# A change to a kernel

A Trainium2 kernel in raw Bass. Each change is traced through the code before it is run; then its result is given, and at the end why.

## The inputs

From the reference program:

~~~python
kernel_name = 'mk_seq_postln_d1_jaxref_r8_ee95e3'
~~~

The reference program's inputs, by name, type and shape:

~~~text
L0_attn_x: float32 [32, 256, 128]
L0_attn_ln_l_g: float32 [128]
L0_attn_ln_l_b: float32 [128]
L0_attn_ln_g_g: float32 [128]
L0_attn_ln_g_b: float32 [128]
L0_attn_wl_in: float32 [384, 128]
L0_attn_bl_in: float32 [384]
L0_attn_wl_out: float32 [128, 128]
L0_attn_bl_out: float32 [128]
L0_attn_wg_in: float32 [384, 128]
L0_attn_bg_in: float32 [384]
L0_attn_wg_out: float32 [128, 128]
L0_attn_bg_out: float32 [128]
L0_ffn_Wg: float32 [128, 8]
L0_ffn_W1: float32 [8, 128, 512]
L0_ffn_b1: float32 [8, 512]
L0_ffn_W2: float32 [8, 512, 128]
L0_ffn_b2: float32 [8, 128]
~~~

## The kernel

This version passes the check below. Parts that the changes do not touch are left out, as marked.

~~~python
from contextlib import ExitStack
import concourse.bass as bass
from concourse import mybir
F32 = mybir.dt.float32
BF16 = mybir.dt.bfloat16
U32 = mybir.dt.uint32
ALU = mybir.AluOpType
ACT = mybir.ActivationFunctionType
AX = mybir.AxisListType.X
P = 128
B, S, D = 32, 256, 128
T = B * S
NH, DH = 16, 8
SCALE = DH ** -0.5
LW = 32
EPS = 1e-5
PAIR = 2 * S
LPAIR = B * LW // PAIR
NPAIR = LPAIR + T // PAIR
LU = 2 * LPAIR
U = LU + B
AHEAD = 2
# ... lines 23 to 27 left out
NBLK = S // LW
STACKS = 4
MAXROW = MASKROW + NBLK
# ... lines 31 to 47 left out
        self.sem, self.steps, self.base, self.k = sem, steps, 0, 0
# ... lines 49 to 64 left out
def upto(p, h=1):
    return p + 2 if p > 0 else h + 1 if p == 0 else 0
def batch(u):
    return u - LU
def build(nc, x, wqkv, bqk, bv_row, ln_cols, wo, bo_row, wg, w1, b1, w2, b2,
          eye_in, tri_in, blockq_in, blockk_in, tokid_in, slot_in, prio_in, out):
    ctx = ExitStack()
    with ctx:
# ... lines 73 to 81 left out
        stack = nc.dram_tensor("stack", [U, 2, P, TERMS, S], BF16, kind="Internal").ap()
# ... lines 83 to 89 left out
def layer(nc, ctx, c, x, needed_first, needed_later, needed_last, blockq_in, blockk_in, stack, x_local, routed, out,
# ... lines 91 to 95 left out
    def sem(name):
        return ctx.enter_context(nc.semaphore(name))
# ... lines 98 to 111 left out
    block_q = sb("block_q", [NBLK, S])
    block_k = sb("block_k", [NBLK, S])
    block_qb = sb("block_qb", [NBLK, S], BF16)
    block_kb = sb("block_kb", [NBLK, S], BF16)
    nomask = sb("nomask", [NBLK, 1, S], BF16)
    qs = sb("qs", [P, STACKS, NH // 2, S], BF16)
    ks = sb("ks", [P, STACKS, NH // 2, S], BF16)
    vp = sb("vp", [P, 6, 2, NH, 32])
    prob = sb("prob", [P, 8, 2 * 2 * S])
    mx = sb("mx", [P, 2, 2, NH])
# ... lines 122 to 124 left out
    oT = sb("oT", [P, 2 * S])
    rden = sb("rden", [P, 4, 8])
    oN = sb("oN", [P, 2, D])
    turned_T = sb("turned_T", [P, 2 * S])
    xr = sb("xr", [P, 2, 2, D])
    y = sb("y", [P, 2, 2, D])
    stats = sb("stats", [P, 2, 6])
    mv = sb("mv", [P, 2, 2])
    veps = sb("veps", [P, 2, 2])
    rstd = sb("rstd", [P, 2, 2])
    scale2 = sb("scale2", [P, 2])
    row = sb("row", [P, 3, 2, ROW])
    o1 = sb("o1", [P, 2, D])
    lmax = sb("lmax", [P, 2])
    shifted = sb("shifted", [P, 2, E])
    gexp = sb("gexp", [P, 2, E])
    gsum = sb("gsum", [P, 2])
    pri = sb("pri", [P, 2, E])
    pmax = sb("pmax", [P, 2])
    mask = sb("mask", [P, 2, E], BF16)
    count = sb("count", [P, 3, E])
    loc = sb("loc", [P, 2, 2, E])
    beyond = sb("beyond", [P, 2, E])
    place = sb("place", [P, 2, E])
    locslot = sb("locslot", [P, 2, E])
    slot = sb("slot", [P, 3, 2], U32)
    ps_b = ps("ps_b", [P, 2, 2 * S])
    ps_a = ps("ps_a", [P, 3, 2 * S])
    ps_o = ps("ps_o", [P, 2 * S])
    ps_m = ps("ps_m", [P, 2 * S])
    ps_f = ps("ps_f", [P, PAIR])
    ps_m_bf = ps_m[:].bitcast(BF16)
    first_loaded = sem("first_loaded")
    later_loaded = sem("later_loaded")
    last_loaded = sem("last_loaded")
    stacks_cleared = sem("stacks_cleared")
    v_cleared = sem("v_cleared")
# ... lines 162 to 168 stand in the diff
    routing_set = sem("routing_set")
    bv_is_turned = sem("bv_is_turned")
    bv_col_ready = sem("bv_col_ready")
    bv_projected = sem("bv_projected")
    bo_ready = sem("bo_ready")
    x_loaded = [sem(f"x_loaded{b}") for b in range(3)]
    fstats_taken = sem("fstats_taken")
    fmv_ready = sem("fmv_ready")
    fvar_ready = sem("fvar_ready")
    frstd_ready = sem("frstd_ready")
    xh_ready = sem("xh_ready")
    xT_ready = sem("xT_ready")
    xg_ready = sem("xg_ready")
    projected_q = sem("projected_q")
    projected_k = sem("projected_k")
    projected_v = sem("projected_v")
    part0_q = sem("part0_q")
    part0_k = sem("part0_k")
    rest_q = sem("rest_q")
    rest_k = sem("rest_k")
    part1_ready = sem("part1_ready")
    part2_ready = sem("part2_ready")
    v_placed = sem("v_placed")
    stack_stored = [sem(f"stack_stored{b}") for b in range(4)]
    stack_loaded = [sem(f"stack_loaded{b}") for b in range(STACKS)]
    xr_loaded = [sem("xr_loaded0"), sem("xr_loaded1")]
    routed_cleared = sem("routed_cleared")
    max_scores = sem("max_scores")
    max_done = sem("max_done")
    max_split = sem("max_split")
    max_turned = sem("max_turned")
    mT_ready = sem("mT_ready")
    max_rows = [sem("max_rows0"), sem("max_rows1")]
    scores = sem("scores")
    exp_done = sem("exp_done")
    pv_done = sem("pv_done")
    oT_ready = sem("oT_ready")
# ... lines 206 to 247 left out
    def first_pair(s):
        return s // 2 + AHEAD if s % 2 == 0 and s // 2 + AHEAD < NPAIR else None
    def second_pair(s):
        return s // 2 + AHEAD if s % 2 == 1 and s // 2 + AHEAD < NPAIR else None
    def banks(p, h=None):
        if p == 0 and h == 1:
            return dict(x=ps_o[:, S:2 * S], q=ps_a[:, 0, S:2 * S], k=ps_a[:, 1, S:2 * S])
        if p == 0 and h == 0:
            return dict(x=ps_f[:, 0:S], q=ps_b[:, 0, 0:S], k=ps_b[:, 1, 0:S])
        if p < AHEAD:
            return dict(x=ps_f[:], q=ps_b[:, 0], k=ps_b[:, 1], v=ps_a[:, 2])
        return dict(x=ps_f[:], q=ps_f[:], k=ps_f[:], v=ps_f[:])
    def columns(h):
        return slice(0, PAIR) if h is None else slice(h * S, (h + 1) * S)
    def part_of(p, slot, h=None):
        first = 12 * (p % 2)
        if h is not None:
            return part[:, first + 6 * h + slot]
        return part[:, first:first + 12].rearrange("p (h t) n -> p h t n", h=2)[:, :, slot]
    def by_unit(ap, h=None):
        return ap if h is not None else ap.rearrange("p (h n) -> p h n", h=2)
    @block.sync
    def _(sp):
        def load_x(p):
            b = p % 3
            wait(sp, xh_ready, upto(p - 3))
            if kind(p):
                for t in range(4):
                    n = 4 * (4 * p + t)
                    sp.dma_start(xt[:, b, t], x[n:n + 4, 0:LW, :]).then_inc(x_loaded[b], 16)
            else:
                sp.dma_start(xt[:, b], rows(x_t, 4 * (p - LPAIR), 4).rearrange("t p d -> p t d")).then_inc(x_loaded[b], 16)
        def store_stack(u):
            p, h = u // 2, u % 2
            sp.wait_ge(part2_ready, upto(p, h))
            first = 12 * (p % 2) + 6 * h
            for t0, n, apart in ((0, 3, 3), (3, 2, 4), (5, 1, 5)):
                src = part[:, first:first + 2 * apart].rearrange("p (s t) n -> p s t n", s=2)[:, :, 0:n]
                sp.dma_start(stack[u, :, :, t0:t0 + n, :].rearrange("s c t n -> c s (t n)"),
                             src.rearrange("p s t n -> p s (t n)")).then_inc(stack_stored[u % 4], 16)
        def place_mask(b0, n):
            sp.wait_ge(stacks_cleared, 2)
            sp.wait_ge(mask_cast, 2)
            for e in range(2):
# ... lines 292 to 298 stand in the diff
            sp.wait_ge(stack_stored[u % 4], 48 * (u // 4 + 1))
            if u < STACKS:
                sp.wait_ge(stacks_cleared, 2)
            if LU <= u < LU + STACKS:
                for e in range(2):
                    at = HALF * e + MASKROW
                    sp.dma_start(qs[at:at + NBLK, b],
                                 nomask[:].to_broadcast([NBLK, NH // 2, S])).then_inc(stack_loaded[b], 16)
            for s, dst in enumerate((qs, ks)):
                src = stack[u, s].rearrange("(g e d) t n -> e (d t) g n", e=2, d=DH)
                for e in range(2):
                    sp.dma_start(dst[HALF * e:HALF * e + STACK, b], src[e]).then_inc(stack_loaded[b], 16)
        def load_xr(u):
            h = u % 2
            wait(sp, y_ready, u - 1)
            if is_local(u):
                for t in range(2):
                    sp.dma_start(xr[:, h, t], x[8 * u + 4 * t:8 * u + 4 * t + 4, 0:LW, :]).then_inc(xr_loaded[h], 16)
                return
            if u == LU:
                sp.wait_ge(y_stored[0], 32)
            if u == LU + 3:
                sp.wait_ge(y_stored[0], 64)
                sp.wait_ge(y_stored[1], 64)
            at = batch(u)
            sp.dma_start(xr[0:LW, h, 0], x_local[at]).then_inc(xr_loaded[h], 16)
            sp.dma_start(xr[LW:P, h, 0], x[at, LW:P, :]).then_inc(xr_loaded[h], 16)
            sp.dma_start(xr[:, h, 1], x[at, P:S, :]).then_inc(xr_loaded[h], 16)
        def place_max(u, half):
            sp.wait_ge(mT_ready, 2 * u + half + 1)
            for e in range(2):
                at = HALF * e + MAXROW
                sp.dma_start(qs[at:at + 3, u % STACKS, 4 * half:4 * half + 4, :],
                             mT[12 * e:12 * e + 12, half, :]).then_inc(max_rows[half], 16)
        def store_y(u):
            sp.wait_ge(y_ready, u + 1)
            for t in range(2):
                sp.dma_start(x_local[8 * u + 4 * t:8 * u + 4 * t + 4],
                             y[:, u % 2, t]).then_inc(y_stored[u % 2], 16)
        def clear_routed(k):
            sp.wait_ge(constants_set, 1)
            sp.dma_start(rows(routed, k * (T // 8), T // 8).rearrange("(p t) r -> p (t r)", p=P),
                         c["empty"][:].rearrange("p t r -> p (t r)")).then_inc(routed_cleared, 16)
        def store_o1(u):
            g = batch(u)
            sp.wait_ge(o1_ready, g + 1)
            sp.dma_start(rows(out, g, 1).rearrange("o (t p) d -> p (o t) d", p=P), o1[:]).then_inc(o1_stored, 16)
        def step(u):
            p = first_pair(u)
            if there(u):
                place_max(u, 1)
            if u % 2 == 0 and 2 < u + 2 < U:
                load_stack(u + 2)
            if u == 0:
                load_stack(3)
            if routes(u - 3):
                store_o1(u - 3)
            if there(u):
                load_xr(u)
            if there(u - 2) and is_local(u - 2):
                store_y(u - 2)
            if there(u + 1):
                place_max(u + 1, 0)
            if u % 2 == 0 and 3 < u + 3 < U:
                load_stack(u + 3)
            if p is not None and p + 2 < NPAIR:
                load_x(p + 2)
            if u % 2 == 1 and u + 3 < U:
                store_stack(u + 3)
                store_stack(u + 4)
            if LU - 1 <= u < LU + 4:
                clear_routed(2 * (u - LU) + 1 if u > LU - 1 else 0)
            if LU <= u < LU + 3:
                clear_routed(2 * (u - LU) + 2)
            if u == LU + 8:
                tail.first_weights(sp)
# ... lines 375 to 393 stand in the diff
    @block.tensor
    def _(pe):
        def turn_first(half):
            pe.wait_ge(xh_ready, upto(0, half))
            for t in range(2):
                last = nc.tensor.transpose(banks(0, half)["x"][:, t * P:(t + 1) * P], xh[:, 0, 2 * half + t], c["ident"][:])
            last.then_inc(xT_ready, 1)
        def project_first(half):
            pe.wait_ge(xg_ready, upto(0, half))
            cols = columns(half)
            nc.tensor.matmul(banks(0, half)["q"], c["wqkv"][:, kind(0), 0:D], xg[:, cols],
                             start=True, stop=True).then_inc(projected_q, 1)
            nc.tensor.matmul(banks(0, half)["k"], c["wqkv"][:, kind(0), D:2 * D], xg[:, cols],
                             start=True, stop=True).then_inc(projected_k, 1)
        def turn_x(p, half):
            if half == 0:
                pe.wait_ge(xh_ready, upto(p))
                pe.wait_ge(xg_ready, upto(min(p, AHEAD) - 1))
                if p > AHEAD:
                    pe.wait_ge(v_placed, p)
            for t in (2 * half, 2 * half + 1):
                last = nc.tensor.transpose(banks(p)["x"][:, t * P:(t + 1) * P], xh[:, p % 2, t], c["ident"][:])
            if half == 1:
                last.then_inc(xT_ready, 1)
        def project_in(p, what, half):
            if half == 0:
                pe.wait_ge(xg_ready, upto(p))
                if what == "q" and p < AHEAD:
                    pe.wait_ge(rest_q, upto(p - 1))
                if what == "k":
                    pe.wait_ge(rest_k if p < AHEAD else rest_q, upto(p - 1) if p < AHEAD else upto(p))
                if what == "v":
                    wait(pe, v_placed if p < AHEAD else rest_k, p if p < AHEAD else upto(p))
            bank = banks(p)[what]
            w = c["wqkv"][:, kind(p)]
            if what == "v":
                for t in (2 * half, 2 * half + 1):
                    last = nc.tensor.matmul(bank[:, t * D:(t + 1) * D], xg[:, t * P:(t + 1) * P], w[:, 2 * D:3 * D],
                                            start=True, stop=True)
                if half == 1:
                    last.then_inc(projected_v, 1)
            elif what == "q":
                last = nc.tensor.matmul(bank[:, half * S:(half + 1) * S], w[:, 0:D], xg[:, half * S:(half + 1) * S],
                                        start=True, stop=True)
                if half == 1:
                    last.then_inc(projected_q, 1)
            else:
                last = nc.tensor.matmul(bank[:, half * S:(half + 1) * S], w[:, D:2 * D], xg[:, half * S:(half + 1) * S],
                                        start=True, stop=True)
                if half == 1:
                    last.then_inc(projected_k, 1)
        def turn_bv():
            pe.wait_ge(bv_ordered, 1)
            for k in range(2):
                last = nc.tensor.transpose(ps_m[:, k * D:(k + 1) * D], bv_turned[:, k], c["ident"][:])
            last.then_inc(bv_is_turned, 1)
        def project_bv():
            pe.wait_ge(bv_col_ready, 1)
            pe.wait_ge(later_loaded, 16 * len(needed_later))
            for k in range(2):
                last = nc.tensor.matmul(ps_m[:, k * D:(k + 1) * D], bv_col[:, k * D:(k + 1) * D], c["wo"][:, k],
                                        start=True, stop=True)
            last.then_inc(bv_projected, 1)
        def max_pass(u, hp, e, qt):
            b = u % STACKS
            if hp == 0 and e == 0 and qt == 0:
# ... lines 460 to 468 stand in the diff
                if n == 0:
                    pe.wait_ge(rest_k, upto(0))
                if n == 2:
                    pe.wait_ge(v_placed, AHEAD)
            keys = slice(qt * P, (qt + 1) * P) if is_local(u) else slice(0, S)
            half = slice(HALF * e, HALF * e + KMAX)
            ins = nc.tensor.matmul(ps_a[:, n % 3, qt * S:qt * S + keys.stop - keys.start],
                                   qs[half, b, hp, qt * P:(qt + 1) * P],
                                   ks[half, b, hp, keys], start=True, stop=True)
            if qt == 1:
                ins.then_inc(max_scores, 1)
        def exp_pass(u, hp, e, kt):
            if kt == 0:
                if e == 1 and hp % 4 == 0:
                    pe.wait_ge(max_rows[hp // 4], 32 * (u + 1))
                if e == 1 and u == 0 and hp == 0:
                    pe.wait_ge(rest_k, upto(AHEAD - 1))
                wait(pe, exp_done, 16 * u + 2 * hp - e)
            n = P if is_local(u) else S
            queries = slice(kt * P, (kt + 1) * P) if is_local(u) else slice(0, S)
            half = slice(HALF * e, HALF * e + KEXP)
            ins = nc.tensor.matmul(ps_b[:, 1 - e, kt * n:(kt + 1) * n],
                                   ks[half, u % STACKS, hp, kt * P:(kt + 1) * P],
                                   qs[half, u % STACKS, hp, queries], start=True, stop=True)
            if kt == 1:
                ins.then_inc(scores, 1)
        def score_half(u, hp, e):
            n = 8 * u + hp + LEAD
            for t in range(2):
                if there(u):
                    exp_pass(u, hp, 1 - e, t)
                if there(n // 8):
                    max_pass(n // 8, n % 8, e, t)
        def p_v(u, q, kt):
            if q == 0 and kt == 0:
                wait(pe, oT_ready, u)
                pe.wait_ge(v_placed, u // 2 + 1)
# ... lines 506 to 563 left out
        def fill(u, hp):
            first, second = first_pair(u), second_pair(u)
# ... lines 566 to 574 left out
            if hp == 1:
# ... lines 576 to 583 left out
                if first is not None:
                    turn_x(first, 0)
                    turn_x(first, 1)
            if hp == 2:
                if second is not None:
# ... lines 589 to 596 left out
            if hp == 3:
# ... lines 598 to 605 left out
                if first is not None:
                    project_in(first, "q", 0)
            if hp == 4:
# ... lines 609 to 614 left out
                if there(u - 1):
                    turn_oN(u - 1)
                if routes(u - 2):
                    turn_x1(u - 2)
                if first is not None:
                    project_in(first, "q", 1)
            if hp == 5:
                if there(u):
                    p_v(u, 1, 0)
                if routes(u - 2):
                    logits(u - 2)
                if there(u - 1):
                    project(u - 1)
            if hp == 6 and there(u):
                p_v(u, 1, 1)
                p_v(u, 2, 0)
            if hp == 7:
                if there(u):
                    p_v(u, 2, 1)
                if first is not None:
                    project_in(first, "k", 0)
                    project_in(first, "k", 1)
        pe.wait_ge(first_loaded, 16 * len(needed_first))
        turn_first(0)
        turn_first(1)
        pe.wait_ge(scaled, 1)
        project_first(0)
        project_first(1)
        project_in(0, "v", 0)
        project_in(0, "v", 1)
        for p in range(1, AHEAD):
            for half in range(2):
                turn_x(p, half)
            for what in "qkv":
                for half in range(2):
                    project_in(p, what, half)
        for n in range(LEAD):
# ... lines 652 to 660 stand in the diff
                turn_max(0, 0)
        for u in range(U + 3):
            for hp in range(8):
                score_half(u, hp, 0)
                score_half(u, hp, 1)
                fill(u, hp)
        pe.wait_ge(exp_done, 16 * U)
        pe.wait_ge(max_done, 16 * U)
        pe.wait_ge(oT_ready, U)
        pe.wait_ge(v_placed, NPAIR)
        tail.tensor(pe)
    @block.scalar
    def _(act):
        def scale_shift(p, h=None):
            act.wait_ge(xT_ready, upto(p, 1 if h is None else h))
            wait(act, projected_v, p)
            k = 2 * kind(p)
            nc.scalar.activation(xg[:, columns(h)], banks(p, h)["x"], ACT.Identity, scale=c["ln"][:, k:k + 1],
                                 bias=c["ln"][:, k + 1:k + 2]).then_inc(xg_ready, 1)
        def first_part_q(p, h=None):
            act.wait_ge(projected_q, upto(p, 1 if h is None else h))
            wait(act, stack_stored[(2 * p) % 4], 48 * (p // 2))
            wait(act, stack_stored[(2 * p + 1) % 4], 48 * (p // 2))
            nc.scalar.activation(part_of(p, 0, h), by_unit(banks(p, h)["q"], h), ACT.Identity,
                                 bias=bq_scaled[:, kind(p):kind(p) + 1]).then_inc(part0_q, 1)
        def first_part_k(p, h=None):
            act.wait_ge(projected_k, upto(p, 1 if h is None else h))
            nc.scalar.activation(part_of(p, 5, h), by_unit(banks(p, h)["k"], h), ACT.Identity,
                                 bias=c["bqk"][:, kind(p), 1:2]).then_inc(part0_k, 1)
        def second_part(p, h=None):
            act.wait_ge(rest_q, upto(p, 1 if h is None else h))
            act.wait_ge(rest_k, upto(p, 1 if h is None else h))
            first = 12 * (p % 2)
            halves = slice(0, 2) if h is None else slice(h, h + 1)
            nc.scalar.copy(part[:, first:first + 12].rearrange("p (h s t) n -> p s h t n", h=2, s=2)[:, :, halves, 1],
                           rest[:].rearrange("p s (h n) -> p s h n", h=2)[:, :, halves]).then_inc(part1_ready, 1)
        def place_v(p, h):
            act.wait_ge(projected_v, p + 1)
            wait(act, v_cleared, 3)
            if p >= AHEAD:
                wait(act, pv_done, 4 * (2 * p + h - 5))
            src = banks(p)["v"][:, 2 * h * D:2 * (h + 1) * D].rearrange("p (k u g j d) -> p (k u) g j d", k=2, u=2, g=2, j=4)
            dst = vp[:, (2 * p + h) % 6].rearrange("p k (u g j) w -> p (k u) g j w", g=2, j=4)
            for g in range(2):
                last = nc.scalar.copy(dst[:, :, g, :, 16 * g:16 * g + DH], src[:, :, g])
# ... lines 706 to 725 left out
        def copy_turned(u):
            first, end = (0 if there(u - 1) else S), (2 * S if routes(u - 2) else S)
# ... lines 728 to 733 left out
            nc.scalar.copy(turned_T[:, first:end], ps_m[:, first:end]).then_inc(turned_copied, 1)
# ... lines 735 to 757 left out
        def step(u):
            first, second = first_pair(u), second_pair(u)
# ... lines 760 to 762 left out
            if second is not None:
# ... lines 764 to 772 left out
            if first is not None:
                scale_shift(first)
            if second is not None:
# ... lines 776 to 780 left out
            if second is not None:
# ... lines 782 to 792 left out
            if first is not None:
                first_part_q(first)
            if second is not None:
# ... lines 796 to 807 left out
        for name, src in needed_first.items():
            act.dma_start(c[name][:], src).then_inc(first_loaded, 16)
# ... lines 810 to 812 left out
        for name, src in needed_later.items():
            act.dma_start(c[name][:], src).then_inc(later_loaded, 16)
# ... lines 815 to 826 left out
        for p in range(1, AHEAD):
# ... lines 828 to 839 left out
    def _(dve):
        def input_stats(p, tiles):
            if tiles[0] == 0:
                dve.wait_ge(x_loaded[p % 3], x_count(p))
            for t in tiles:
                last = nc.vector.bn_stats(fstats[:, t], xt[:, p % 3, t])
            if tiles[-1] == 3:
                last.then_inc(fstats_taken, 1)
        def input_variance(p):
            dve.wait_ge(fstats_taken, p + 1)
            wait(dve, xh_ready, upto(p - 2))
            for t in range(4):
                last = nc.vector.bn_aggr(fmv[:, p % 2, t], fstats[:, t])
            last.then_inc(fmv_ready, 1)
            dve.wait_ge(fmv_ready, p + 1)
            wait(dve, frstd_ready, p)
            nc.vector.tensor_scalar(fveps[:], fmv[:, p % 2, :, 1], EPS, None, ALU.add).then_inc(fvar_ready, 1)
        def take_rest_q(p, h=None):
            dve.wait_ge(part0_q, upto(p, 1 if h is None else h))
            wait(dve, part2_ready, upto(p - 1))
            nc.vector.scalar_tensor_tensor(out=by_unit(rest[:, 0, columns(h)], h), in0=by_unit(banks(p, h)["q"], h),
                                           scalar=bq_scaled[:, kind(p):kind(p) + 1],
                                           in1=part_of(p, 0, h), op0=ALU.add, op1=ALU.subtract).then_inc(rest_q, 1)
        def take_rest_k(p, h=None):
            dve.wait_ge(part0_k, upto(p, 1 if h is None else h))
            wait(dve, part2_ready, upto(p - 1))
            nc.vector.scalar_tensor_tensor(out=by_unit(rest[:, 1, columns(h)], h), in0=by_unit(banks(p, h)["k"], h),
                                           scalar=c["bqk"][:, kind(p), 1:2],
                                           in1=part_of(p, 5, h), op0=ALU.add, op1=ALU.subtract).then_inc(rest_k, 1)
        def normalize_first(p, halves):
            dve.wait_ge(frstd_ready, p + 1)
            for h in halves:
# ... lines 872 to 874 left out
                if p == 0 or h == 1:
                    last.then_inc(xh_ready, 1)
        def third_first(p, h=None):
            dve.wait_ge(part1_ready, upto(p, 1 if h is None else h))
            for s, (slot1, slot2) in enumerate(((1, 2), (4, 3))):
                last = nc.vector.tensor_tensor(part_of(p, slot2, h), by_unit(rest[:, s, columns(h)], h), part_of(p, slot1, h),
                                               ALU.subtract)
            last.then_inc(part2_ready, 1)
# ... lines 883 to 915 left out
        def norm_o(u):
            dve.wait_ge(rden_ready, u + 1)
            wait(dve, oN_turned, u)
            nc.vector.tensor_tensor(oN[:].rearrange("p t (g d) -> p (t g) d", d=DH).rearrange("p (a g) d -> p a g d", a=4),
                                    turned[:, :, :, 0:DH],
                                    rden[:].unsqueeze(3).to_broadcast([P, 4, 8, DH]), ALU.mult).then_inc(o_normed, 1)
        lg = ps_m[:, S:S + 2 * E].rearrange("p (t e) -> p t e", t=2)
        def logit_max(u):
            dve.wait_ge(logits_ready, batch(u) + 1)
            nc.vector.reduce_max(lmax[:], lg, axis=AX).then_inc(lmax_ready, 1)
        def shift_logits(u):
            g = batch(u)
            dve.wait_ge(lmax_ready, g + 1)
            nc.vector.tensor_tensor(shifted[:], lg, lmax[:].unsqueeze(2).to_broadcast([P, 2, E]),
                                    ALU.subtract).then_inc(logits_read, 1)
        def priorities(u):
            dve.wait_ge(logits_read, batch(u) + 1)
            nc.vector.scalar_tensor_tensor(out=pri[:], in0=shifted[:], scalar=0.0, in1=c["prio"][:],
                                           op0=ALU.is_ge, op1=ALU.mult).then_inc(pri_ready, 1)
        def top_priority(u):
            dve.wait_ge(pri_ready, batch(u) + 1)
            nc.vector.reduce_max(pmax[:], pri[:], axis=AX).then_inc(pmax_ready, 1)
        def expert_mask(u):
            g = batch(u)
            dve.wait_ge(pmax_ready, g + 1)
            wait(dve, places_ready, g)
            nc.vector.tensor_tensor(mask[:], pri[:], pmax[:].unsqueeze(2).to_broadcast([P, 2, E]),
                                    ALU.is_equal).then_inc(mask_ready, 1)
        def gate_sum(u):
            dve.wait_ge(gexp_ready, batch(u) + 1)
            nc.vector.reduce_sum(gsum[:], gexp[:], axis=AX).then_inc(gsum_ready, 1)
        def gate(u):
            g = batch(u)
            dve.wait_ge(gsum_ready, g + 1)
            nc.vector.reciprocal(row[:, g % 3, :, D], gsum[:]).then_inc(gate_ready, 1)
        def pick_slot(u):
            g = batch(u)
            dve.wait_ge(places_ready, g + 1)
            wait(dve, scattered[g % 3], 32 * (g // 3))
            nc.vector.reduce_max(slot[:, g % 3], locslot[:], axis=AX).then_inc(slot_ready, 1)
# ... lines 956 to 962 stand in the diff
            if at == (0, 1) and routes(u - 3):
                expert_mask(u - 3)
            if at == (1, 0) and routes(u - 3):
                gate_sum(u - 3)
            if at == (1, 1) and routes(u - 3):
                gate(u - 3)
            if at == (2, 0):
# ... lines 970 to 976 stand in the diff
                    norm_o(u - 1)
            if at == (4, 0) and late is not None:
                input_variance(late)
            if at == (5, 0) and early is not None:
                input_stats(early, (0, 1))
            if at == (5, 1) and u == LU:
                dve.wait_ge(last_loaded, 16 * len(needed_last))
                nc.vector.tensor_copy(c["base"][:, 1], c["slot0"][:, 0])
                nc.vector.tensor_copy(c["tri_bf"][:], c["tri"][:]).then_inc(routing_set, 1)
            if at == (5, 1) and routes(u - 3):
                pick_slot(u - 3)
            if at == (6, 0) and first is not None:
                take_rest_q(first)
            if at == (6, 1):
                if there(u - 1):
                    add_residual(u - 1)
                if routes(u - 2):
                    logit_max(u - 2)
            if at == (7, 0):
                if routes(u - 2):
                    shift_logits(u - 2)
                if routes(u - 1):
                    statistics(u - 1)
            if at == (7, 1):
                if routes(u - 2):
                    priorities(u - 2)
                if routes(u - 1):
                    mean_variance(u - 1)
        nc.vector.memset(c["powm"][:], -0.5).then_inc(pow_set, 1)
        nc.vector.memset(ks[:].bitcast(F32), TWO_MINUS_ONES).then_inc(stacks_cleared, 1)
        nc.vector.memset(nomask[:].bitcast(U32), 0).then_inc(stacks_cleared, 1)
        dve.wait_ge(mask_loaded, 32)
        nc.vector.tensor_copy(block_qb[:], block_q[:]).then_inc(mask_cast, 1)
        nc.vector.tensor_copy(block_kb[:], block_k[:]).then_inc(mask_cast, 1)
        input_stats(0, (0, 1, 2, 3))
        input_variance(0)
        dve.wait_ge(first_loaded, 16 * len(needed_first))
        nc.vector.tensor_scalar(bq_scaled[:], c["bqk"][:, :, 0], SCALE, None, ALU.mult)
        nc.vector.tensor_scalar(c["wqkv"][:, :, 0:D], c["wqkv"][:, :, 0:D], SCALE, None, ALU.mult).then_inc(scaled, 1)
        normalize_first(0, (0, 1))
        input_stats(1, (0, 1, 2, 3))
        input_variance(1)
        take_rest_q(0, 0)
        take_rest_k(0, 0)
        take_rest_q(0, 1)
        third_first(0, 0)
        take_rest_k(0, 1)
        third_first(0, 1)
        normalize_first(1, (0, 1))
        dve.wait_ge(v_cleared, 1)
        for g in range(2):
            dst = vp[:].rearrange("p c k (u g j) w -> p (c k u) g j w", g=2, j=4)
            nc.vector.memset(dst[:, :, g, :, 16 * g + DH:16 * g + DH + 1], 1.0).then_inc(v_cleared, 1)
# ... lines 1030 to 1038 stand in the diff
                last = nc.vector.tensor_copy(
# ... lines 1040 to 1053 stand in the diff
            for hp in range(8):
                n = 8 * u + hp + LEAD
                for e in range(2):
                    fill(u, hp, e)
                    if there(n // 8):
                        take_max(n // 8, n % 8, e)
        tail.vector(dve)
    @block.gpsimd
    def _(pool):
        def input_deviation(p):
            pool.wait_ge(fvar_ready, p + 1)
            wait(pool, xh_ready, upto(p - 1))
            nc.gpsimd.tensor_tensor(frstd[:], fveps[:], c["powm"][:, 0:4], ALU.pow).then_inc(frstd_ready, 1)
        def normalize_input(p):
            pool.wait_ge(frstd_ready, p + 1)
            wait(pool, xT_ready, upto(p - 2))
            for t in range(4):
                last = nc.gpsimd.tensor_scalar(xh[:, p % 2, t], xt[:, p % 3, t], fmv[:, p % 2, t, 0:1],
                                               frstd[:, t:t + 1], ALU.subtract, ALU.mult)
            last.then_inc(xh_ready, 1)
        def third_part(p):
            pool.wait_ge(part1_ready, upto(p))
            for s, (slot1, slot2) in enumerate(((1, 2), (4, 3))):
                last = nc.gpsimd.tensor_tensor(part_of(p, slot2), by_unit(rest[:, s]), part_of(p, slot1), ALU.subtract)
            last.then_inc(part2_ready, 1)
        def split_max(u, half):
            pool.wait_ge(max_done, 16 * u + 8 * half + 8)
            wait(pool, max_turned, 2 * u + half - 1)
            src = mx[:, u % 2, :, 8 * half:8 * half + 8].rearrange("p t (e g) -> p t e g", e=2)
            r, part = mrest[:, half].rearrange("p t (e g) -> p t e g", e=2), mpart[:, half]
            split_chain.start(2 * u + half)
            split_chain.link(pool, nc.gpsimd.tensor_copy(part[:, :, :, 0], src))
            split_chain.link(pool, nc.gpsimd.tensor_tensor(r, src, part[:, :, :, 0], ALU.subtract))
            split_chain.link(pool, nc.gpsimd.tensor_copy(part[:, :, :, 1], r))
            split_chain.end()
            nc.gpsimd.tensor_tensor(part[:, :, :, 2], r, part[:, :, :, 1], ALU.subtract).then_inc(max_split, 1)
        def bias_residual(u):
            h = u % 2
# ... lines 1092 to 1097 left out
            nc.gpsimd.tensor_tensor(xr[:, h], xr[:, h], c["bo"][:, 1 if is_local(u) else 0].unsqueeze(1).to_broadcast([P, 2, D]),
# ... lines 1099 to 1115 left out
            for t in range(2):
                last = nc.gpsimd.tensor_scalar(row[:, g % 3, t, 0:D], y[:, u % 2, t], mv[:, t, 0:1], rstd[:, 0, t:t + 1],
                                               ALU.subtract, ALU.mult)
            last.then_inc(x1_ready, 1)
        def queue_places(u):
            g = batch(u)
            pool.wait_ge(counts_copied, g + 1)
            if g == 0:
                pool.wait_ge(routing_set, 1)
            b = c["base"]
            place_chain.start(g)
            place_chain.link(pool, nc.gpsimd.tensor_tensor(loc[:], count[:, 0:2].unsqueeze(1).to_broadcast([P, 2, 2, E]),
                                                           b[:].unsqueeze(2).to_broadcast([P, 2, 2, E]), ALU.add))
            place_chain.link(pool, nc.gpsimd.tensor_scalar(beyond[:], loc[:, 0], CAP + 0.5, NOWHERE, ALU.is_gt, ALU.mult))
            place_chain.link(pool, nc.gpsimd.tensor_tensor(place[:], loc[:, 1], beyond[:], ALU.add))
            nc.gpsimd.tensor_tensor(locslot[:], place[:], mask[:], ALU.mult).then_inc(places_ready, 1)
            place_chain.link(pool, nc.gpsimd.tensor_tensor(b[:], b[:], count[:, 2:3].to_broadcast([P, 2, E]), ALU.add))
            place_chain.end()
        def scatter(u):
            g = batch(u)
            if g == 0:
                pool.wait_ge(routed_cleared, 16 * 8)
            pool.wait_ge(slot_ready, g + 1)
            pool.wait_ge(gate_ready, g + 1)
            pool.wait_ge(row_numbered, g + 1)
            for t in range(2):
                pool.indirect_dma_start(out=routed, out_offset=bass.IndirectOffsetOnAxis(ap=slot[:, g % 3, t:t + 1], axis=0),
                                        in_=row[:, g % 3, t, :], in_offset=None, bounds_check=T - 1,
                                        oob_is_err=False).then_inc(scattered[g % 3], 16)
        def step(u):
            first, second = first_pair(u), second_pair(u)
            if routes(u - 2):
                deviation(u - 2)
                norm_rows(u - 2)
            if there(u + 1):
                split_max(u + 1, 0)
            if there(u - 1):
# ... lines 1153 to 1159 stand in the diff
                third_part(second)
            if there(u + 1):
                split_max(u + 1, 1)
            if routes(u - 3):
                scatter(u - 3)
        nc.gpsimd.memset(vp[:], 0.0).then_inc(v_cleared, 1)
        pool.wait_ge(pow_set, 1)
        input_deviation(0)
# ... lines 1168 to 1177 stand in the diff
        tail.gpsimd(pool)
class Programs:
    def __init__(self, first_weights, sync, tensor, scalar, vector, gpsimd):
        self.first_weights, self.sync, self.tensor = first_weights, sync, tensor
        self.scalar, self.vector, self.gpsimd = scalar, vector, gpsimd
def experts(nc, ctx, c, weights, routed, out, routed_scattered, default_stored, lent):
    w1, b1, w2, b2 = weights
    routed_t = routed.rearrange("(n p) r -> n p r", p=P)
    out_rows = out.rearrange("b s d -> (b s) d")
    def sb(name, shape, dt=F32):
        return ctx.enter_context(nc.sbuf_tensor(name, shape, dt))
    def sem(name):
        return ctx.enter_context(nc.semaphore(name))
    w1_sb = sb("w1_sb", [P, 2, F])
    w2_sb = sb("w2_sb", [P, 2, FT, D])
    b1_sb = sb("b1_sb", [P, 2, FT])
    b2_sb = sb("b2_sb", [P, 2, D])
    rows_sb = sb("rows_sb", [P, 4, CT, ROW])
    xT = sb("xT", [P, 2, CH])
    xb = sb("xb", [P, 2, CT, D])
    z = sb("z", [P, 2, CT, D])
    stats = sb("e_stats", [P, CT, 6])
    mv = sb("e_mv", [P, 2, CT, 2])
    quarter = sb("e_quarter", [P, 2, CT])
    root = sb("e_root", [P, 2, CT])
    inverse = sb("e_inverse", [P, 2, CT])
    other = sb("e_other", [P, 2, CT])
    sd = sb("e_sd", [P, 2, CT])
    rstd = sb("e_rstd", [P, 2, CT])
    set_root = sb("set_root", [P, 8])
    res = sb("res", [P, 4, CT, D])
    dest = sb("dest", [P, 4, CT], U32)
    hT = lent["hT"][:].rearrange("p a b -> p (a b)")[:, 0:2 * FT * CH].rearrange("p (k f n) -> p k f n", k=2, f=FT)
    ps_x, ps_h, ps_y = lent["ps_x"], lent["ps_h"], lent["ps_y"]
    w_loaded = [sem("w_loaded0"), sem("w_loaded1")]
    rows_loaded = [sem(f"rows_loaded{h}") for h in range(4)]
    rows_turned = sem("rows_turned")
# ... lines 1215 to 1232 left out
    def load_w(sp, e, ie, he):
# ... lines 1234 to 1237 left out
        sp.dma_start(b2_sb[:, he], rows(b2, e, 1).to_broadcast([P, D])).then_inc(w_loaded[he], 16)
# ... lines 1239 to 1404 left out
def kernel(**inputs):
# ... lines 1406 to 1417 left out
    same = blk[None, :] == np.arange(NBLK)[:, None]
# ... lines 1419 to 1446 left out
~~~

## The check

Each version is built for the chip and then run in the instruction-level simulator with its race detector on. The run must end, and the outputs must be finite and agree with the reference within bounds. A version can fail by a data race, a semaphore race, a deadlock, NaN or inf, wrong values, a read of memory that it has not written, or a refusal by the build. The simulator fills memory that was never written with NaN and refuses most reads of bytes that still belong to an earlier tile.

## Change 1, to the kernel above

~~~diff
--- before.py
+++ after.py
@@ -162,7 +162,7 @@
     pow_set = sem("pow_set")
     mask_loaded = sem("mask_loaded")
     mask_cast = sem("mask_cast")
-    mask_placed = sem("mask_placed")
+    mask_placed = [sem("mask_placed0"), sem("mask_placed2")]
     scaled = sem("scaled")
     constants_set = sem("constants_set")
     bv_ordered = sem("bv_ordered")
@@ -292,7 +292,7 @@
                 for dst, src in ((qs, block_qb), (ks, block_kb)):
                     at = HALF * e + MASKROW
                     sp.dma_start(dst[at:at + NBLK, b0:b0 + n].rearrange("p b g n -> p (b g) n"),
-                                 src[:].unsqueeze(1).to_broadcast([NBLK, n * NH // 2, S])).then_inc(mask_placed, 16)
+                                 src[:].unsqueeze(1).to_broadcast([NBLK, n * NH // 2, S])).then_inc(mask_placed[b0 // 2], 16)
         def load_stack(u):
             b = u % STACKS
             wait(sp, scores, 16 * (u - STACKS + 1))
@@ -375,19 +375,19 @@
         load_x(0)
         load_x(1)
         place_mask(0, 2)
+        load_x(2)
+        load_x(3)
+        place_mask(2, 2)
         store_stack(0)
         load_stack(0)
         store_stack(1)
         load_stack(1)
-        load_x(2)
         store_stack(2)
         store_stack(3)
         for name, src in needed_last.items():
             sp.dma_start(c[name][:], src).then_inc(last_loaded, 16)
         place_max(0, 0)
-        place_mask(2, 2)
         load_stack(2)
-        load_x(3)
         for u in range(U + 3):
             step(u)
         tail.sync(sp)
@@ -460,9 +460,9 @@
                 extra = 0 if u < LU else 32
                 pe.wait_ge(stack_loaded[b], 64 * (u // STACKS + 1) + extra)
                 if u == 0:
-                    pe.wait_ge(mask_placed, 64)
+                    pe.wait_ge(mask_placed[0], 64)
                 if u == 2:
-                    pe.wait_ge(mask_placed, 128)
+                    pe.wait_ge(mask_placed[1], 64)
             n = 16 * u + 2 * hp + e
             if qt == 0:
                 wait(pe, max_done, n - 2)
@@ -652,9 +652,9 @@
             for t in range(2):
                 max_pass(n // 8, n % 8, 0, t)
                 max_pass(n // 8, n % 8, 1, t)
-            if n == 0:
+            if n == 1:
                 turn_bv()
-            if n == 2:
+            if n == 3:
                 project_bv()
             if n == 6:
                 pe.wait_ge(bo_ready, 1)
@@ -956,7 +956,7 @@
         def fill(u, hp, e):
             first, second = first_pair(u), second_pair(u)
             early = second + 2 if second is not None and second + 2 < NPAIR else None
-            late = first + 1 if first is not None and first + 1 < NPAIR else None
+            late = first + 1 if first is not None and AHEAD + 1 < first + 1 < NPAIR else None
             at = (hp, e)
             if at == (0, 0) and routes(u - 3):
                 top_priority(u - 3)
@@ -970,7 +970,7 @@
                 if second is not None:
                     take_rest_k(second)
                 if late is not None:
-                    input_stats(late, (2, 3) if late > AHEAD + 1 else (0, 1, 2, 3))
+                    input_stats(late, (2, 3))
             if at == (3, 0):
                 if there(u - 1):
                     invert_denominators(u - 1)
@@ -1030,9 +1030,8 @@
         nc.vector.tensor_copy(c["ident_bf"][:], c["ident"][:])
         nc.vector.memset(c["ones_bf"][:], 1.0)
         nc.vector.memset(c["base"][:, 0], 0.0)
-        take_rest_q(1)
-        take_rest_k(1)
-        third_first(1)
+        input_stats(AHEAD, (0, 1, 2, 3))
+        input_variance(AHEAD)
         dve.wait_ge(later_loaded, 16 * len(needed_later))
         for k in range(2):
             for n in range(2):
@@ -1040,14 +1039,16 @@
                     bv_turned[:, k, 64 * n:64 * n + 64].rearrange("p (j g d) -> p j g d", j=4, g=2),
                     c["bv"][:, k, 64 * n:64 * n + 64].rearrange("p (g j d) -> p j g d", g=2, j=4))
         last.then_inc(bv_ordered, 1)
+        take_rest_q(1)
+        input_stats(AHEAD + 1, (0, 1, 2, 3))
+        take_rest_k(1)
+        input_variance(AHEAD + 1)
+        third_first(1)
         for n in range(LEAD):
             if n == 5:
                 dve.wait_ge(bv_projected, 1)
                 nc.vector.tensor_tensor(c["bo"][:], ps_m[:, 0:2 * D].rearrange("p (k d) -> p k d", k=2), c["bo"][:],
                                         ALU.add).then_inc(bo_ready, 1)
-            if n == 6:
-                input_stats(AHEAD, (0, 1, 2, 3))
-                input_variance(AHEAD)
             for e in range(2):
                 take_max(n // 8, n % 8, e)
         for u in range(U + 3):
@@ -1153,7 +1154,7 @@
                 bias_residual(u - 1)
             if routes(u - 3):
                 queue_places(u - 3)
-            if first is not None and first + 1 < NPAIR:
+            if first is not None and AHEAD + 1 < first + 1 < NPAIR:
                 input_deviation(first + 1)
                 normalize_input(first + 1)
             if second is not None:
@@ -1168,10 +1169,10 @@
         input_deviation(1)
         nc.gpsimd.memset(c["empty"][:, :, 0:D + 1], 0.0)
         nc.gpsimd.memset(c["empty"][:, :, D + 1:ROW], NOWHERE).then_inc(constants_set, 1)
+        for p in (AHEAD, AHEAD + 1):
+            input_deviation(p)
+            normalize_input(p)
         split_max(0, 0)
-        input_deviation(2)
-        pool.wait_ge(xh_ready, upto(1))
-        normalize_input(2)
         split_max(0, 1)
         for u in range(U + 3):
             step(u)
~~~

### Trace

1. The hunks in order.
 - Semaphores: `mask_placed` becomes two semaphores, indexed `b0 // 2` in `place_mask`.
 - Sync prologue: `load_x(2)`, `load_x(3)` and `place_mask(2, 2)` move ahead of `store_stack(0)`. They touch xt slots 2 and 0 and the mask rows of qs/ks buffers 2 and 3.
 - Tensor: waits on `mask_placed[0]` and `[1]` at 64. `turn_bv` moves from n 0 to n 1 and `project_bv` from n 2 to n 3 (ps_m).
 - Vector fill: `late` now excludes pair 3, and its tiles are always (2, 3).
 - Vector prologue: stats and variance of pairs 2 and 3 come before the max loop. `take_rest_q(1)`, `take_rest_k(1)` and `third_first(1)` move behind the bv reorder. These use fstats, fmv, fveps and rest.
 - Gpsimd step: the guard now excludes pair 3.
 - Gpsimd prologue: deviation and normalization of pairs 2 and 3 come before `split_max(0, 0)`. The explicit `xh_ready` wait goes.

2. Values. `upto(-1)=0`, `upto(0)=2`, `upto(1)=3`, `upto(2)=4`, `upto(3)=5`. LPAIR is 32·32/512 = 2 and NPAIR is 2+16 = 18. Pair 0 increments `xh_ready` twice, and every later pair does so once.

3. Mask semaphores. Each `place_mask` call issues 2·2 = 4 DMAs of 16, so 64 go to index 0 (b0=0) and 64 to index 1 (b0=2). Each wait therefore needs every increment of its own semaphore. Could the two groups mix, since both are now in flight early? With one semaphore they could: the Trainium skill on DMA says that a later DMA's engine completions can fill an earlier one's count. The split closes that. Unit 3 reads buffer 3 on the PE after unit 2's wait, and that wait covers both buffers.

4. Earlier mask writes. `place_mask(2, 2)` waits for `stacks_cleared` 2 and `mask_cast` 2, so the memset of ks and both casts are done. Its rows start at MASKROW and number NBLK. `place_max` starts at MAXROW = MASKROW + NBLK, so the two are disjoint. The nomask writes of units LU onward wait on `scores` of much older units, which follow the PE's mask wait.

5. x loads. `load_x(2)` fills the unused slot 2. `load_x(3)` overwrites slot 0. Are pair 0's readers finished? It waits for `xh_ready` 2, which `normalize_first(0, (0, 1))` reaches. The vector `input_stats(0)` was waited for through `fstats_taken` before that. The wait can block sync, but the vector engine reaches pair 0's normalization needing only `load_x(0)`, the mask and first loads and the pool's `input_deviation(0)`. None of these stands behind `load_x(3)`, since the sync prologue is fully printed and begins with `load_x(0)`. The vector's `x_loaded[0]` wait for pair 0 is also over before pair 3 adds to it. `load_x(4)` comes in `step(0)`, as before.

6. Vector statistics for pair 2. `input_stats(2)` writes fstats. Its last reader is `input_variance(1)`, whose `bn_aggr` was waited for by `fmv_ready` 2. `input_variance(2)` waits for `fstats_taken` 3 and `xh_ready` 2 (fmv slot 0 free), then `fmv_ready` 3, then `frstd_ready` 2. The last comes from the pool's `input_deviation(1)`, which precedes the new loop. fveps is then free.

7. Pair 3. `input_stats(3)` follows `fmv_ready` 3, so fstats is free. `input_variance(3)` waits for `xh_ready` 3, given by `normalize_first(1, (0, 1))` on the same queue earlier, and then for `frstd_ready` 3. Does the pool give that without needing pair 3? Its `input_deviation(2)` needs `fvar_ready` 3 and `xh_ready` 3, both already issued. So the vector engine proceeds and `fvar_ready` reaches 4.

8. Pool prologue. The removed wait was `xh_ready >= 3`, and `input_deviation(2)` carries `wait(pool, xh_ready, upto(1))`, also 3. frstd is thus not overwritten under `normalize_first(1)`. The pool's increments of `xh_ready` also stay behind the vector's. `normalize_input(2)` waits for `xT_ready` 2 before writing xh slot 0, and makes `xh_ready` 4. `input_deviation(3)` waits for `fvar_ready` 4 and `xh_ready` 4, which protects frstd across Q7 cores too. `normalize_input(3)` waits for `frstd_ready` 4 and `xT_ready` 3, so the PE has turned pair 1 out of xh slot 1. `turn_x(1)` runs before any max pass, so this does not need `split_max`. The xt slot 0 data is ordered through the vector's `x_loaded` wait and `fvar_ready`.

9. Does the steady state join up? At u=0 first=2 and first+1=3, so 3 < 3 is false on both engines. At u=1 second=2 gives early=4: stats (0, 1). At u=2 first=3 gives late=4: stats (2, 3), variance, and pool deviation and normalization of 4. Pair 3 is done once and pair 4 once. The last trip is first=16 at u=28, late=17, which is below 18; first=17 gives none. `input_variance(4)` needs `xh_ready` 4 and `frstd_ready` 4, both reached in the prologue. The PE reads xh slot 0 for pair 2 at u=0, and `normalize_input(4)` waits for `xT_ready` 4.

10. Delayed rest of pair 1. `take_rest_q(1)` now stands behind `later_loaded`. The scalar queue issues those DMAs ahead of its `for p in range(1, AHEAD)` loop, so no cycle runs through them. PE `project_in(1, ...)` needs `rest_q` and `rest_k` only at `upto(0)` = 2. `second_part(1)` needs 3 of each, and both rest operations precede `third_first(1)`, which waits for `part1_ready` 3. The statistics between them wait on pair 3's load (step 5) and, as in step 7, on the pool. ps_b is first overwritten by `exp_pass`, which waits for `rest_k` 3; the in-order vector queue then has q's read behind it too.

11. bv moves. `turn_bv` now follows the passes of hp 1. Those need `v_placed` 2 (index 2) and `max_done` 1 (index 3). The vector reaches `take_max` after `third_first(1)`, hence after `second_part(1)`. Could the scalar engine stand waiting for `bv_is_turned` before `place_v(1, ...)` or `second_part(1)`? That would be a cycle. For `second_part(1)` the old program excludes it: `bv_ordered` then came after `third_first(1)`, which itself needed `part1_ready` 3. For `place_v(1, ...)` the deciding scalar lines (815 to 839) are left out. The printed code shows no such cycle.

12. `project_bv` at n 3 follows index 7, which needs `max_done` 5. The vector waits for `bv_projected` only before its n 5, after 10 increments. It needs hp 4 scores for n 4, and the PE issues them after `project_bv`, whose waits do not involve the vector's n 4. At n 6 the PE waits for `bo_ready` from the vector's n 5. For that the PE must have passed hp 6's waits, `max_done` 10 and 11. The vector has 10 before n 5 and 12 after it, and its n 5 needs only hp 5 scores. ps_m keeps its order: transpose, scalar read through `bv_col_ready`, matmul, vector read, then `turn_max`.

13. Deadlock through `split_max(0, 0)`: it needs `max_done` 8, and the pool arrives there after work that depends only on the vector prologue and `turn_x(1)`. `place_max(0, 0)` on sync follows the stores of pair 1, which need `third_first(1)`. That depends on nothing later on sync.

14. Weighing. No race, mixed semaphore or cycle was found in the printed lines. The riskiest new access is the pool's early write of xh slot 1 and frstd for pair 3; `wait(pool, xT_ready, upto(p - 2))` and `wait(pool, xh_ready, upto(p - 1))` close it. The remaining risk is the scalar order around `bv_is_turned`, in the lines left out. The forecast is a pass.

Verdict before the run: it passes the check (chance of passing: 87 in 100).

### Result

The version passed the check. It also gave the right result on a Trainium2 chip.

## Why change 1 passed

A near version failed with a semaphore race:

~~~text
SemaphoreRace: PE (I-1037) waits for semaphore $108 mask_placed >= 64, which can be met by SP (I-62) (incremented it to 16), SP (I-63) (incremented it to 32), SP (I-64) (incremented it to 48), SP (I-65) (incremented it to 64) and also by SP (I-71) (incremented it to 80), SP (I-72) (incremented it to 96), SP (I-73) (incremented it to 112), SP (I-74) (incremented it to 128): on hardware the wait may pass after either.
~~~

From that version to this one:

~~~diff
--- before.py
+++ after.py
@@ -163,5 +163,5 @@
     mask_loaded = sem("mask_loaded")
     mask_cast = sem("mask_cast")
-    mask_placed = sem("mask_placed")
+    mask_placed = [sem("mask_placed0"), sem("mask_placed2")]
     scaled = sem("scaled")
     constants_set = sem("constants_set")
@@ -293,5 +293,5 @@
                     at = HALF * e + MASKROW
                     sp.dma_start(dst[at:at + NBLK, b0:b0 + n].rearrange("p b g n -> p (b g) n"),
-                                 src[:].unsqueeze(1).to_broadcast([NBLK, n * NH // 2, S])).then_inc(mask_placed, 16)
+                                 src[:].unsqueeze(1).to_broadcast([NBLK, n * NH // 2, S])).then_inc(mask_placed[b0 // 2], 16)
         def load_stack(u):
             b = u % STACKS
@@ -461,7 +461,7 @@
                 pe.wait_ge(stack_loaded[b], 64 * (u // STACKS + 1) + extra)
                 if u == 0:
-                    pe.wait_ge(mask_placed, 64)
+                    pe.wait_ge(mask_placed[0], 64)
                 if u == 2:
-                    pe.wait_ge(mask_placed, 128)
+                    pe.wait_ge(mask_placed[1], 64)
             n = 16 * u + 2 * hp + e
             if qt == 0:
~~~

The change is most exposed where both mask groups are now in flight early. `place_mask(0, 2)` and `place_mask(2, 2)` each issue four DMAs of 16. Only `load_x(2)` and `load_x(3)` stand between them, and neither waits for the first group's completion or for the PE.

The near version kept one `mask_placed`. Its message says that the PE's `mask_placed >= 64` can be met by SP I-62 to I-65 and also by I-71 to I-74. These are two groups of four increments, the two calls. That one wait, which covers units 0 and 1, then does not by itself show that the mask rows of buffers 0 and 1 had landed.

The line that prevents this is `.then_inc(mask_placed[b0 // 2], 16)`, with the waits `mask_placed[0], 64` and `mask_placed[1], 64`. Each wait now needs every increment its semaphore gets.

In the kernel before the change one semaphore sufficed. `place_mask(2, 2)` stood behind `place_max(0, 0)`, whose `sp.wait_ge(mT_ready, 2 * u + half + 1)` needs unit 0's max passes, so the PE had already passed its wait for 64.

The deciding rule is in the message, and the Trainium skill's page on DMA agrees: when DMAs in flight share a semaphore, a later one's engine completions can fill the count. The early work on pairs 2 and 3 is held by the `xh_ready`, `xT_ready` and `frstd_ready` waits.

The trace in hindsight. The decisive step is 3: it asks whether the two groups can mix, recounts 4 · 16 = 64 for each, and closes the doubt on the split semaphore. It does not name what protected the single semaphore before, the `mT_ready` wait in `place_max(0, 0)`. Steps 5 to 9 close the early statistics and normalization of pairs 2 and 3, and their counts hold when recomputed.



Step 11 rested on left-out scalar lines for `place_v(1, ...)` against `bv_is_turned`; the pass settles that no deadlock lies there in the simulator, and the right result on the chip agrees.

To carry over. When DMAs that share a completion semaphore are moved ahead of a wait that kept their groups apart, check whether a partial-count wait can be met by the later group; a semaphore for each group, waited for at its full count, closes it.
